# Let self-attention of batch b start before cross-attention of batch b-1 has finished

A Trainium2 kernel in Tile, reviewed for correctness before it was run.

## The reference

~~~python
import numpy as np
import jax
import jax.numpy as jnp
def _softmax(x, axis=-1):
    return jax.nn.softmax(x, axis=axis)
def _gelu(x):
    return jax.nn.gelu(x, approximate=True)
def _silu(x):
    return jax.nn.silu(x)
def _sigmoid(x):
    return jax.nn.sigmoid(x)
def _layernorm(x, axis=-1, eps=1e-05):
    m = jnp.mean(x, axis=axis, keepdims=True)
    v = jnp.var(x, axis=axis, keepdims=True)
    return (x - m) / jnp.sqrt(v + eps)
def _scatter_add(tgt, idx, src, axis=0):
    return tgt.at[idx].add(src)
def _segment_sum(src, seg, n):
    return jax.ops.segment_sum(src, seg, n)
kernel_name = 'mk_decoder_postln_d1_seqx_r4_fb9617'
def setup_inputs(seed: int=0):
    np.random.seed(seed)
    _w = jnp.asarray
    def _rec_inputs():
        import jax
        import jax.numpy as jnp
        _rk = jax.random.key(seed)
        x = -0.0002928 + 1 * jax.random.normal(jax.random.fold_in(_rk, 1), (8, 256, 512), jnp.float32)
        _lenS = 256 - jax.random.randint(jax.random.fold_in(_rk, 7), (8,), 0, max(1, 256 // 4) + 1, jnp.int32)
        _lenS2 = 256 - jax.random.randint(jax.random.fold_in(_rk, 8), (8,), 0, max(1, 256 // 4) + 1, jnp.int32)
        _ctx_2048P = jax.random.normal(jax.random.fold_in(_rk, 11), (8, 16, 512), jnp.float32)
        _ctx_2048c = jax.random.dirichlet(jax.random.fold_in(_rk, 511), 0.3 * jnp.ones((16,), jnp.float32), (8, 256))
        _ctx_2048t = jnp.einsum('bsk,bkd->bsd', _ctx_2048c, _ctx_2048P)
        _ctx_2048t = _ctx_2048t * jax.lax.rsqrt(jnp.mean(jnp.square(_ctx_2048t)) + 1e-12) * 0.953939
        ctx_2048 = -1.39393e-06 + 0.999914 * (_ctx_2048t + 0.3 * jax.random.normal(jax.random.fold_in(_rk, 611), (8, 256, 512), jnp.float32))
        return (x, ctx_2048)
    x, ctx_2048 = _rec_inputs()
    def _L0_attn_setup():
        import jax, jax.numpy as jnp
        import numpy as np
        NUM_HEADS = 16
        CHUNK = 128
        def _bitlinear(x, w, b):
            w_scale = jnp.maximum(jnp.mean(jnp.abs(w)), 1e-05)
            w_norm = w / w_scale
            w_q = jax.lax.stop_gradient(jnp.sign(w_norm) - w_norm) + w_norm
            x_scale = jnp.maximum(jnp.max(jnp.abs(x), axis=-1, keepdims=True), 1e-05)
            x_norm = x / x_scale * 127.0
            x_q = jax.lax.stop_gradient(jnp.round(x_norm) - x_norm) + x_norm
            return jnp.einsum('...i,oi->...o', x_q, w_q) * (x_scale * w_scale / 127.0) + b
        def _rmsnorm(x, w, eps=1e-06):
            return x * jax.lax.rsqrt(jnp.mean(x * x, axis=-1, keepdims=True) + eps) * w
        key = jax.random.key(seed)
        ks = jax.random.split(key, 8)
        B, N, C = (2, 1024, 512)
        def w(k, shape):
            return jax.random.normal(k, shape, jnp.float32) * 0.02
        return {'x': jax.random.normal(ks[0], (B, N, C), jnp.float32), 'qkv_w': w(ks[1], (3 * C, C)), 'qkv_b': w(ks[2], (3 * C,)), 'gate_w': w(ks[3], (C, C)), 'gate_b': w(ks[4], (C,)), 'proj_w': w(ks[5], (C, C)), 'proj_b': w(ks[6], (C,)), 'norm_w': jnp.ones((C,), jnp.float32)}
    _L0_attn_all = _L0_attn_setup()
    _L0_attn_in = {k: v for k, v in _L0_attn_all.items() if k in ('qkv_w', 'qkv_b', 'gate_w', 'gate_b', 'proj_w', 'proj_b', 'norm_w')}
    del _L0_attn_all
    def _L0_xattn_setup():
        import jax, jax.numpy as jnp
        import numpy as np
        HID = 512
        H = 32
        HK = 8
        G = H // HK
        D = HID // H
        T = 256
        W_ATT = 64
        W_SSM = 64
        def _heads(x, n):
            B, Tt, _ = x.shape
            return x.reshape(B, Tt, n, D).transpose(0, 2, 1, 3)
        def _attend(q, k, v):
            pos = jnp.arange(T)
            rel = pos[None, :] - pos[:, None]
            slopes = jnp.power(2.0, -8.0 * jnp.arange(H, dtype=jnp.float32) / H)
            alibi = slopes[:, None, None] * rel.astype(jnp.float32)
            bias = jnp.concatenate([alibi, alibi], axis=-1)
            delta = -rel
            ssm_mask = (delta >= 0) & (delta < W_SSM)
            att_mask = (delta >= 0) & (delta < W_ATT)
            mask = jnp.concatenate([ssm_mask, att_mask], axis=-1)
            scores = jnp.einsum('bhqd,bhkd->bhqk', q, k) / np.sqrt(D).astype(np.float32)
            scores = scores + bias[None]
            scores = jnp.where(mask[None, None], scores, -jnp.inf)
            wei = jax.nn.softmax(scores, axis=-1)
            return jnp.einsum('bhqk,bhkd->bhqd', wei, v)
        key = jax.random.key(seed)
        ks = jax.random.split(key, 8)
        s = lambda fan_in: 1.0 / np.sqrt(fan_in)
        return {'hidden_states': jax.random.normal(ks[0], (2, T, HID), jnp.float32), 'ssm_states': jax.random.normal(ks[1], (2, T, HID), jnp.float32), 'Wq': jax.random.normal(ks[2], (2 * HID, HID), jnp.float32) * s(2 * HID), 'Wk': jax.random.normal(ks[3], (HID, HK * D), jnp.float32) * s(HID), 'Wv': jax.random.normal(ks[4], (HID, HK * D), jnp.float32) * s(HID), 'Wsk': jax.random.normal(ks[5], (HID, HK * D), jnp.float32) * s(HID), 'Wsv': jax.random.normal(ks[6], (HID, HK * D), jnp.float32) * s(HID), 'Wo': jax.random.normal(ks[7], (HID, HID), jnp.float32) * s(HID)}
    _L0_xattn_all = _L0_xattn_setup()
    _L0_xattn_in = {k: v for k, v in _L0_xattn_all.items() if k in ('Wq', 'Wk', 'Wv', 'Wsk', 'Wsv', 'Wo')}
    del _L0_xattn_all
    def _L0_ffn_setup():
        import jax, jax.numpy as jnp
        import numpy as np
        B, S, D_IN, D_OUT, E, R = (4, 512, 512, 512, 8, 16)
        SCALING = 32.0 / 16.0
        key = jax.random.key(seed)
        ks = jax.random.split(key, 7)
        return {'x': jax.random.normal(ks[0], (B, S, D_IN), jnp.float32), 'base_w': jax.random.normal(ks[1], (D_OUT, D_IN), jnp.float32) * 0.02, 'base_b': jax.random.normal(ks[2], (D_OUT,), jnp.float32) * 0.02, 'router_w': jax.random.normal(ks[3], (E, D_IN), jnp.float32) * 0.02, 'router_b': jax.random.normal(ks[4], (E,), jnp.float32) * 0.02, 'lora_A': jax.random.normal(ks[5], (E, D_IN, R), jnp.float32) * 0.02, 'lora_B': jax.random.normal(ks[6], (E, R, D_OUT), jnp.float32) * 0.02}
    _L0_ffn_all = _L0_ffn_setup()
    _L0_ffn_in = {k: v for k, v in _L0_ffn_all.items() if k in ('base_w', 'base_b', 'router_w', 'router_b', 'lora_A', 'lora_B')}
    del _L0_ffn_all
    return {'x': x, 'ctx_2048': ctx_2048, 'L0_attn_qkv_w': _L0_attn_in['qkv_w'], 'L0_attn_qkv_b': _L0_attn_in['qkv_b'], 'L0_attn_gate_w': _L0_attn_in['gate_w'], 'L0_attn_gate_b': _L0_attn_in['gate_b'], 'L0_attn_proj_w': _L0_attn_in['proj_w'], 'L0_attn_proj_b': _L0_attn_in['proj_b'], 'L0_attn_norm_w': _L0_attn_in['norm_w'], 'L0_xattn_Wq': _L0_xattn_in['Wq'], 'L0_xattn_Wk': _L0_xattn_in['Wk'], 'L0_xattn_Wv': _L0_xattn_in['Wv'], 'L0_xattn_Wsk': _L0_xattn_in['Wsk'], 'L0_xattn_Wsv': _L0_xattn_in['Wsv'], 'L0_xattn_Wo': _L0_xattn_in['Wo'], 'L0_ffn_base_w': _L0_ffn_in['base_w'], 'L0_ffn_base_b': _L0_ffn_in['base_b'], 'L0_ffn_router_w': _L0_ffn_in['router_w'], 'L0_ffn_router_b': _L0_ffn_in['router_b'], 'L0_ffn_lora_A': _L0_ffn_in['lora_A'], 'L0_ffn_lora_B': _L0_ffn_in['lora_B']}
def reference(x, ctx_2048, L0_attn_qkv_w, L0_attn_qkv_b, L0_attn_gate_w, L0_attn_gate_b, L0_attn_proj_w, L0_attn_proj_b, L0_attn_norm_w, L0_xattn_Wq, L0_xattn_Wk, L0_xattn_Wv, L0_xattn_Wsk, L0_xattn_Wsv, L0_xattn_Wo, L0_ffn_base_w, L0_ffn_base_b, L0_ffn_router_w, L0_ffn_router_b, L0_ffn_lora_A, L0_ffn_lora_B):
    import jax
    import jax.numpy as jnp
    def _L0_attn_ref(x, qkv_w, qkv_b, gate_w, gate_b, proj_w, proj_b, norm_w):
        import jax, jax.numpy as jnp
        import numpy as np
        NUM_HEADS = 16
        CHUNK = 128
        def _bitlinear(x, w, b):
            w_scale = jnp.maximum(jnp.mean(jnp.abs(w)), 1e-05)
            w_norm = w / w_scale
            w_q = jax.lax.stop_gradient(jnp.sign(w_norm) - w_norm) + w_norm
            x_scale = jnp.maximum(jnp.max(jnp.abs(x), axis=-1, keepdims=True), 1e-05)
            x_norm = x / x_scale * 127.0
            x_q = jax.lax.stop_gradient(jnp.round(x_norm) - x_norm) + x_norm
            return jnp.einsum('...i,oi->...o', x_q, w_q) * (x_scale * w_scale / 127.0) + b
        def _rmsnorm(x, w, eps=1e-06):
            return x * jax.lax.rsqrt(jnp.mean(x * x, axis=-1, keepdims=True) + eps) * w
        B, N, C = x.shape
        H, L = (NUM_HEADS, CHUNK)
        D = C // H
        scale = D ** (-0.5)
        qkv = _bitlinear(x, qkv_w, qkv_b).reshape(B, N, 3, H, D)
        q, k, v = (qkv[:, :, 0], qkv[:, :, 1], qkv[:, :, 2])
        g = jax.nn.sigmoid(_bitlinear(x, gate_w, gate_b)).reshape(B, N, H, D)
        nc = N // L
        def chunks(t):
            return t.reshape(B, nc, L, H, D).transpose(1, 0, 2, 3, 4)
        qc, kc, vc, gc = map(chunks, (q, k, v, g))
        def step(kv_state, inp):
            qi, ki, vi, gi = inp
            attn = jax.nn.softmax(jnp.einsum('blhd,blgd->blhg', qi, ki) * scale, axis=-1)
            local = jnp.einsum('blhg,blgd->blhd', attn, vi)
            recur = jnp.einsum('blhd,bhde->blhe', qi, kv_state)
            decay = jnp.mean(gi, axis=1)[..., None]
            kv_update = jnp.einsum('blhd,blhe->bhde', ki, vi)
            return (kv_state * decay + kv_update, local + recur)
        kv0 = jnp.zeros((B, H, D, D), x.dtype)
        _, out = jax.lax.scan(step, kv0, (qc, kc, vc, gc))
        out = out.transpose(1, 0, 2, 3, 4).reshape(B, N, C)
        return _bitlinear(_rmsnorm(out, norm_w), proj_w, proj_b)
    def _L0_xattn_ref(hidden_states, ssm_states, Wq, Wk, Wv, Wsk, Wsv, Wo):
        import jax, jax.numpy as jnp
        import numpy as np
        HID = 512
        H = 32
        HK = 8
        G = H // HK
        D = HID // H
        T = 256
        W_ATT = 64
        W_SSM = 64
        def _heads(x, n):
            B, Tt, _ = x.shape
            return x.reshape(B, Tt, n, D).transpose(0, 2, 1, 3)
        def _attend(q, k, v):
            pos = jnp.arange(T)
            rel = pos[None, :] - pos[:, None]
            slopes = jnp.power(2.0, -8.0 * jnp.arange(H, dtype=jnp.float32) / H)
            alibi = slopes[:, None, None] * rel.astype(jnp.float32)
            bias = jnp.concatenate([alibi, alibi], axis=-1)
            delta = -rel
            ssm_mask = (delta >= 0) & (delta < W_SSM)
            att_mask = (delta >= 0) & (delta < W_ATT)
            mask = jnp.concatenate([ssm_mask, att_mask], axis=-1)
            scores = jnp.einsum('bhqd,bhkd->bhqk', q, k) / np.sqrt(D).astype(np.float32)
            scores = scores + bias[None]
            scores = jnp.where(mask[None, None], scores, -jnp.inf)
            wei = jax.nn.softmax(scores, axis=-1)
            return jnp.einsum('bhqk,bhkd->bhqd', wei, v)
        B = hidden_states.shape[0]
        q = _heads(jnp.concatenate([ssm_states, hidden_states], axis=-1) @ Wq, H)
        k = _heads(hidden_states @ Wk, HK)
        v = _heads(hidden_states @ Wv, HK)
        ssm_k = _heads(ssm_states @ Wsk, HK)
        ssm_v = _heads(ssm_states @ Wsv, HK)
        rep = lambda x: jnp.repeat(x, G, axis=1)
        kcat = jnp.concatenate([rep(ssm_k), rep(k)], axis=2)
        vcat = jnp.concatenate([rep(ssm_v), rep(v)], axis=2)
        o = _attend(q, kcat, vcat)
        o = o.transpose(0, 2, 1, 3).reshape(B, T, HID)
        return o @ Wo
    def _L0_ffn_ref(x, base_w, base_b, router_w, router_b, lora_A, lora_B):
        import jax, jax.numpy as jnp
        import numpy as np
        B, S, D_IN, D_OUT, E, R = (4, 512, 512, 512, 8, 16)
        SCALING = 32.0 / 16.0
        b, s, d_in = x.shape
        n = b * s
        e = lora_A.shape[0]
        d_out = lora_B.shape[-1]
        result = jnp.einsum('bsd,od->bso', x, base_w) + base_b
        logits = jnp.einsum('bsd,ed->bse', x, router_w) + router_b
        probs = jax.nn.softmax(logits.astype(jnp.float32), axis=-1)
        top_vals, top_idx = jax.lax.top_k(probs, 2)
        top_vals = top_vals / jnp.sum(top_vals, axis=-1, keepdims=True)
        top_vals = top_vals.astype(x.dtype)
        flat_idx = top_idx.reshape(n, 2)
        flat_val = top_vals.reshape(n, 2)
        gate = jnp.zeros((n, e), x.dtype).at[jnp.arange(n)[:, None], flat_idx].set(flat_val)
        xf = x.reshape(n, d_in)
        mid = jnp.einsum('nd,edr->ner', xf, lora_A)
        mid = mid * gate[:, :, None]
        lora_out = jnp.einsum('ner,erd->nd', mid, lora_B)
        return result + SCALING * lora_out.reshape(b, s, d_out)
    x = _layernorm(x + _L0_attn_ref(x, L0_attn_qkv_w, L0_attn_qkv_b, L0_attn_gate_w, L0_attn_gate_b, L0_attn_proj_w, L0_attn_proj_b, L0_attn_norm_w), axis=-1)
    x = _layernorm(x + _L0_xattn_ref(x, ctx_2048, L0_xattn_Wq, L0_xattn_Wk, L0_xattn_Wv, L0_xattn_Wsk, L0_xattn_Wsv, L0_xattn_Wo), axis=-1)
    x = _layernorm(x + _L0_ffn_ref(x, L0_ffn_base_w, L0_ffn_base_b, L0_ffn_router_w, L0_ffn_router_b, L0_ffn_lora_A, L0_ffn_lora_B), axis=-1)
    return x
_drawn_inputs = setup_inputs
def setup_inputs(seed=0):
    import zlib
    import numpy as np
    out = dict(_drawn_inputs(seed))
    spreads = {'L0_attn_norm_w': (1.0, 0.2)}
    factors = {'L0_attn_proj_b': 2.808, 'L0_ffn_base_b': 3.17, 'L0_ffn_router_b': 6.094}
    for name, (base, spread) in spreads.items():
        noise = np.random.default_rng([zlib.crc32(name.encode()), seed]).standard_normal(out[name].shape)
        drawn = base * np.exp(spread * noise) if base else spread * noise
        out[name] = jnp.asarray(drawn.astype(out[name].dtype))
    for name, factor in factors.items():
        out[name] = (out[name] * factor).astype(out[name].dtype)
    return out
~~~

## The kernel before

This version passed the check below.

~~~python
from contextlib import ExitStack
import concourse.bass as bass
import concourse.tile as tile
from concourse import mybir
from concourse.masks import make_identity
from concourse._compat import with_exitstack
F32 = mybir.dt.float32
BF16 = mybir.dt.bfloat16
U32 = mybir.dt.uint32
AF = mybir.ActivationFunctionType
ALU = mybir.AluOpType
AX = mybir.AxisListType
P = 128
C = 512
KC = C // P
H1, D1 = 16, 32
H2, HK, G2, D2, W2 = 32, 8, 4, 16, 64
NKB = 4
E, R = 8, 16
SCALING = 32.0 / 16.0
LN_EPS = 1e-5
RMS_EPS = 1e-6
ROUND = 1.5 * 2.0**23
MASKED = -1e30
@with_exitstack
def decoder_kernel(
    ctx: ExitStack,
    tc: tile.TileContext,
    x: bass.AP,
    ctxT: bass.AP,
    qkv_wT: bass.AP,
    qkv_b: bass.AP,
    proj_wT: bass.AP,
    proj_b: bass.AP,
    norm_w: bass.AP,
    wq: bass.AP,
    wk: bass.AP,
    wv: bass.AP,
    wsk: bass.AP,
    wsv: bass.AP,
    wo: bass.AP,
    base_wT: bass.AP,
    base_b: bass.AP,
    mid_w: bass.AP,
    router_b: bass.AP,
    lora_b: bass.AP,
    out: bass.AP,
):
    nc = tc.nc
    B, T, _ = x.shape
    NT = T // P
    const = ctx.enter_context(tc.tile_pool(name="const", bufs=1))
    psum = ctx.enter_context(tc.tile_pool(name="psum", bufs=2, space=bass.MemoryType.PSUM))
    def mm_tile(name):
        return psum.tile([P, C], F32, tag="mm", name=name, bufs=2)
    def tr_tile(name, dt=F32):
        return psum.tile([P, KC, P], dt, tag="mm", name=name, bufs=2)
    def sc_tile(name):
        return psum.tile([P, 2, C], F32, tag="sc", name=name, bufs=2)
    def mm(out, left, right, **how):
        tc.keep_in_program_order(nc.tensor.matmul(out, left, right, **how))
    def tr(out, src, by):
        tc.keep_in_program_order(nc.tensor.transpose(out, src, by))
    ident = const.tile([P, P], F32, name="ident")
    make_identity(nc, ident)
    ident_h = const.tile([P, P], BF16, name="ident_h")
    nc.vector.tensor_copy(ident_h, ident)
    ones = const.tile([P, P], F32, name="ones")
    nc.vector.memset(ones, 1.0)
    neg_half = const.tile([P, 1], F32, name="neg_half")
    nc.vector.memset(neg_half, -0.5)
    def row_tile(src, n, name):
        t = const.tile([P, n], F32, name=name)
        nc.scalar.dma_start(t, src.to_broadcast([P, n]))
        return t
    wqkv = const.tile([P, KC, 3 * C], BF16, name="wqkv")
    wproj = const.tile([P, KC, C], BF16, name="wproj")
    def bit_weights(pool, src, dst, name):
        n = src.shape[1] // C
        sums = const.tile([P, n], F32, name=f"{name}_sums")
        for i in range(n):
            w = pool.tile([P, KC, C], F32, tag="stage", name=f"{name}_{i}")
            nc.sync.dma_start(
                w, src[:, i * C : (i + 1) * C].rearrange("(k p) o -> p k o", p=P)
            )
            nc.vector.tensor_reduce(
                sums[:, i : i + 1], w, AX.XY, ALU.add, apply_absolute_value=True
            )
            nc.scalar.activation(dst[:, :, i * C : (i + 1) * C], w, AF.Sign)
        total = mm_tile(f"{name}_total")
        for i in range(n):
            mm(total[:, 0:1], ones, sums[:, i : i + 1], start=(i == 0), stop=(i == n - 1))
        scale = const.tile([P, 1], F32, name=f"{name}_scale")
        nc.vector.tensor_scalar(
            scale, total[:, 0:1], 1.0 / (src.shape[0] * src.shape[1]), 1e-5, ALU.mult, ALU.max
        )
        nc.vector.tensor_scalar(scale, scale, 1.0 / 127.0, None, ALU.mult)
        return scale
    xin = ctx.enter_context(tc.tile_pool(name="xin", bufs=2))
    x_tiles, c_tiles = {}, {}
    def load_x(b):
        x_tiles[b] = xin.tile([P, NT, C], F32, tag="x", name=f"x_{b}")
        nc.sync.dma_start(x_tiles[b], x[b].rearrange("(c p) d -> p c d", p=P))
    def load_ctx(b):
        c_tiles[b] = xin.tile([P, KC, T], F32, tag="ctx", name=f"ctx_{b}", bufs=1)
        nc.sync.dma_start(
            c_tiles[b], ctxT[:, b * T : (b + 1) * T].rearrange("(k p) t -> p k t", p=P)
        )
    load_x(0)
    load_ctx(0)
    load_x(1)
    with tc.tile_pool(name="stage", bufs=2) as stage:
        qkv_scale = bit_weights(stage, qkv_wT, wqkv, "qkv")
        proj_scale = bit_weights(stage, proj_wT, wproj, "proj")
    qkv_bias = row_tile(qkv_b, 3 * C, "qkv_bias")
    proj_bias = row_tile(proj_b, C, "proj_bias")
    norm_row = row_tile(norm_w, C, "norm_row")
    def load_w(src, name):
        k, n = src.shape[0] // P, src.shape[1]
        t = const.tile([P, k, n], F32, name=name)
        nc.scalar.dma_start(t, src.rearrange("(k p) n -> p k n", p=P))
        return t
    wq_sb = load_w(wq, "wq_sb")
    wk_sb, wv_sb = load_w(wk, "wk_sb"), load_w(wv, "wv_sb")
    wsk_sb, wsv_sb = load_w(wsk, "wsk_sb"), load_w(wsv, "wsv_sb")
    wo_sb = load_w(wo, "wo_sb")
    base_sb = load_w(base_wT, "base_sb")
    mid_sb = load_w(mid_w, "mid_sb")
    lora_sb = const.tile([P, C], F32, name="lora_sb")
    nc.scalar.dma_start(lora_sb, lora_b)
    base_bias = row_tile(base_b, C, "base_bias")
    router_bias = row_tile(router_b, E, "router_bias")
    experts = const.tile([P, E], F32, name="experts")
    nc.gpsimd.iota(
        experts, [[1, E]], base=0, channel_multiplier=0, allow_small_or_imprecise_dtypes=True
    )
    parity = const.tile([P, 2], F32, name="parity")
    nc.vector.tensor_reduce(
        parity, ident.rearrange("p (g s d) -> p s g d", s=2, d=D2), AX.XY, ALU.add
    )
    slope_row = const.tile([1, H2], F32, name="slope_row")
    for gp in range(2):
        for kv in range(HK):
            for g2 in range(2):
                i = (gp * HK + kv) * 2 + g2
                h = kv * G2 + 2 * gp + g2
                nc.any.memset(slope_row[:, i : i + 1], 2.0 ** (-8.0 * h / H2))
    slope = const.tile([H2, 1], F32, name="slope")
    nc.sync.dma_start(slope, slope_row)
    def split3(parts, src, scratch, sign=1.0):
        nc.scalar.activation(parts[0], src, AF.Copy, scale=sign)
        nc.vector.scalar_tensor_tensor(
            scratch, src, sign, parts[0], ALU.mult, ALU.subtract
        )
        nc.gpsimd.tensor_copy(parts[1], scratch)
        nc.gpsimd.tensor_tensor(parts[2], scratch, parts[1], ALU.subtract)
    qb_rows = W2 + 6
    q_left = const.tile([qb_rows, P], BF16, name="q_left")
    nc.vector.memset(q_left, 0.0)
    for g2 in range(2):
        nc.vector.tensor_copy(q_left[0:W2, g2 * W2 : (g2 + 1) * W2], ident[0:W2, 0:W2])
        cols = q_left[W2:qb_rows, g2 * W2 : (g2 + 1) * W2]
        nc.gpsimd.memset(cols, 1.0)
        if g2 == 0:
            nc.gpsimd.affine_select(
                cols, cols, [[0, W2]], ALU.is_ge, 0.0, base=2, channel_multiplier=-1
            )
        else:
            nc.gpsimd.affine_select(
                cols, cols, [[0, W2]], ALU.is_ge, 0.0, base=-3, channel_multiplier=1
            )
    q_right = const.tile([qb_rows, 2, 4, 2, 2, P], BF16, name="q_right")
    q_mask = q_right[0:W2].rearrange("q a r p j (s k) -> q (a r p) j s k", s=2)
    nc.gpsimd.memset(q_mask, 0.0)
    nc.gpsimd.affine_select(
        q_mask,
        q_mask,
        [[0, 16], [W2, 2], [0, 2], [1, W2]],
        ALU.is_ge,
        MASKED,
        base=-1,
        channel_multiplier=-1,
    )
    nc.gpsimd.affine_select(
        q_mask,
        q_mask,
        [[0, 16], [-W2, 2], [0, 2], [-1, W2]],
        ALU.is_ge,
        MASKED,
        base=W2,
        channel_multiplier=1,
    )
    with tc.tile_pool(name="alibi", bufs=1) as alibi:
        keys = alibi.tile([H2, 2, 2, W2], F32, name="keys")
        nc.gpsimd.iota(
            keys,
            [[W2, 2], [0, 2], [1, W2]],
            base=0,
            channel_multiplier=0,
            allow_small_or_imprecise_dtypes=True,
        )
        nc.vector.tensor_scalar(keys, keys, slope, None, ALU.mult)
        parts = alibi.tile([H2, 3, 2, 2, W2], BF16, name="key_parts")
        rest = alibi.tile([H2, 2, 2, W2], F32, name="key_rest")
        split3([parts[:, i] for i in range(3)], keys, rest)
        for g2 in range(2):
            for i in range(3):
                row = W2 + 3 * g2 + i
                nc.sync.dma_start(
                    q_right[row : row + 1].rearrange("o a r p j k -> o (a r p) (j k)"),
                    parts[g2:H2:2, i].rearrange("h j s k -> h (j s k)"),
                )
        k_rows = 99
        k_left = const.tile([k_rows, P], BF16, name="k_left")
        for s in range(2):
            nc.vector.tensor_copy(k_left[0:W2, s * W2 : (s + 1) * W2], ident[0:W2, 0:W2])
        nc.vector.memset(k_left[W2 : W2 + 32], 1.0)
        nc.gpsimd.iota(
            k_left[96:k_rows],
            [[0, 2], [1, W2]],
            base=0,
            channel_multiplier=0,
            allow_small_or_imprecise_dtypes=True,
        )
        k_rights = [
            const.tile([k_rows, 2, H2, W2], BF16, name=f"k_right_{i}") for i in range(2)
        ]
        first = k_rights[0]
        nc.gpsimd.memset(first[0:W2], 0.0)
        nc.gpsimd.affine_select(
            first[0:W2, 0],
            first[0:W2, 0],
            [[0, H2], [1, W2]],
            ALU.is_ge,
            MASKED,
            base=0,
            channel_multiplier=-1,
        )
        nc.gpsimd.affine_select(
            first[0:W2, 1],
            first[0:W2, 1],
            [[0, H2], [-1, W2]],
            ALU.is_ge,
            MASKED,
            base=-1,
            channel_multiplier=1,
        )
        nc.vector.memset(first[W2 : W2 + 32], 0.0)
        for times, rows, halves in ((1.0, 96, (0, 1)), (float(W2), 67, (0,))):
            wide = alibi.tile([H2, W2], F32, tag="wide", name=f"wide_{rows}")
            nc.vector.memset(wide, times)
            nc.vector.tensor_scalar(wide, wide, slope, None, ALU.mult)
            wparts = alibi.tile([H2, 3, W2], BF16, tag="wparts", name=f"wparts_{rows}")
            wrest = alibi.tile([H2, W2], F32, tag="wrest", name=f"wrest_{rows}")
            split3([wparts[:, i] for i in range(3)], wide, wrest)
            for i in range(3):
                for half in halves:
                    nc.sync.dma_start(first[rows + i : rows + i + 1, half], wparts[:, i])
        for other_right in k_rights[1:]:
            nc.sync.dma_start(other_right, first)
    vk = const.tile([P, NKB, 2, 4, 2, D2], F32, name="values")
    nc.gpsimd.memset(vk, 0.0)
    one_rows = const.tile([P, 2, 2, D2], F32, name="one_rows")
    nc.vector.memset(one_rows, 0.0)
    for p in range(2):
        nc.vector.memset(one_rows[:, p, p], 1.0)
    same = const.tile([P, P], BF16, name="same")
    nc.gpsimd.memset(same, 1.0)
    other = const.tile([P, C], BF16, name="other")
    nc.gpsimd.memset(other, 0.0)
    for r in range(4):
        for t, fill, pattern in (
            (same, 0.0, [[1, 8], [0, H1]]),
            (other, MASKED, [[0, 4], [1, 8], [0, H1]]),
        ):
            rows = t[32 * r : 32 * r + 32]
            nc.gpsimd.affine_select(
                rows,
                rows,
                pattern,
                ALU.is_equal,
                fill,
                base=0,
                channel_multiplier=-1,
            )
    same_k = const.tile([P, P], BF16, name="same_k")
    nc.gpsimd.tensor_copy(same_k, same)
    ones_h = const.tile([4, P], BF16, name="ones_h")
    nc.vector.memset(ones_h, 1.0)
    for k in range(3):
        nc.sync.dma_start(same_k[8 + k : P : 32], ones_h)
    other_ks = [const.tile([P, C], BF16, name=f"other_k_{i}") for i in range(2)]
    for other_k in other_ks:
        nc.gpsimd.tensor_copy(other_k, other)
    state = const.tile([P, KC, P], F32, name="state")
    nc.gpsimd.memset(state, 0.0)
    work = ctx.enter_context(tc.tile_pool(name="work", bufs=2))
    small = ctx.enter_context(tc.tile_pool(name="small", bufs=4))
    def inv_sqrt(dst, src, mul, add, name):
        t = small.tile([P, 1], F32, tag="var", name=f"{name}_v")
        nc.gpsimd.tensor_scalar(t, src, mul, add, ALU.mult, ALU.add)
        nc.gpsimd.tensor_tensor(dst, t, neg_half, ALU.pow)
    def layer_norm(z, name):
        stats = small.tile([P, 6], F32, tag="stats", name=f"{name}_st")
        nc.vector.bn_stats(stats, z)
        mv = small.tile([P, 2], F32, tag="mv", name=f"{name}_mv")
        nc.vector.bn_aggr(mv, stats)
        rstd = small.tile([P, 1], F32, tag="rstd", name=f"{name}_r")
        inv_sqrt(rstd, mv[:, 1:2], 1.0, LN_EPS, name)
        nc.vector.tensor_scalar(z, z, mv[:, 0:1], rstd, ALU.subtract, ALU.mult)
    def quantize(src, scaled, w_scale, name):
        amax = small.tile([P, 1], F32, tag="amax", name=f"{name}_a")
        nc.vector.tensor_reduce(amax, src, AX.X, ALU.max, apply_absolute_value=True)
        nc.vector.tensor_scalar(amax, amax, 1e-5, None, ALU.max)
        inv = small.tile([P, 1], F32, tag="inv", name=f"{name}_i")
        nc.vector.reciprocal(inv, amax)
        oscale = small.tile([P, 1], F32, tag="oscale", name=f"{name}_s")
        nc.vector.tensor_scalar(oscale, amax, w_scale, None, ALU.mult)
        nc.vector.tensor_scalar(scaled, src, inv, 127.0, ALU.mult, ALU.mult)
        q = work.tile([P, C], BF16, tag="quant", name=f"{name}_q")
        nc.vector.tensor_scalar(q, scaled, ROUND, ROUND, ALU.add, ALU.subtract)
        return q, oscale
    def transpose_rows(dst, src, name):
        tp = tr_tile(name, src.dtype)
        by = ident_h if src.dtype == BF16 else ident
        for k in range(KC):
            tr(tp[:, k, :], src[:, k * P : (k + 1) * P], by)
        nc.scalar.copy(dst, tp)
    done = set()
    def step(length, wait=0.0, banks=(), after=None):
        return length, wait, banks, after
    def weave(threads):
        clock, pairs, turn = 0.0, [0.0, 0.0], 0
        threads = [[thread, next(thread), 0.0] for thread in threads]
        while threads:
            best = None
            for t in threads:
                (length, wait, banks, after), since = t[1:]
                if after is not None and after not in done:
                    continue
                start = max(
                    clock, since + wait, *(pairs[(turn + i) % 2] for i in range(len(banks)))
                )
                if best is None or start < best[0]:
                    best = start, t
            start, t = best
            length, _, banks, _ = t[1]
            clock = start + length
            for drain in banks:
                pairs[turn] = clock + drain
                turn = 1 - turn
            t[1] = next(t[0], None)
            t[2] = clock
            if t[1] is None:
                threads.remove(t)
    x1s, x2s = {}, {}
    def attention(b, c):
        n = f"a{b}_{c}"
        if c:
            yield step(0.0, after=("a_av", b, c - 1))
        elif b:
            yield step(0.0, after=("x", b - 1))
        xc = x_tiles[b][:, c, :]
        q, oscale = quantize(
            xc, work.tile([P, C], F32, tag="xn", name=f"{n}_n", bufs=1), qkv_scale, n
        )
        yield step(0.3, 3.0)
        xqT = work.tile([P, KC, P], BF16, tag="quantT", name=f"{n}_qT")
        transpose_rows(xqT, q, f"{n}_qp")
        yield step(2.7, 1.0)
        qkv = work.tile([P, 3, H1, D1], F32, tag="qkv", name=f"{n}_qkv", bufs=1)
        for i in range(3):
            ps = mm_tile(f"{n}_qkv{i}")
            for kc in range(KC):
                mm(
                    ps,
                    xqT[:, kc, :],
                    wqkv[:, kc, i * C : (i + 1) * C],
                    start=(kc == 0),
                    stop=(kc == KC - 1),
                )
            nc.vector.scalar_tensor_tensor(
                qkv[:, i].rearrange("p h d -> p (h d)"),
                ps,
                oscale,
                qkv_bias[:, i * C : (i + 1) * C],
                ALU.mult,
                ALU.add,
            )
        vg = work.tile([P, 4, 4, D1], F32, tag="vg", name=f"{n}_vg", bufs=1)
        for r in range(4):
            for t in range(4):
                at = 32 * r + 8 * t
                nc.sync.dma_start(vg[:, r, t, :], qkv[at : at + 8, 2])
        qkT = work.tile([P, 2, 32 * H1], F32, tag="qkT", name=f"{n}_qkT", bufs=1)
        for i in range(2):
            nc.vector.transpose(qkT[:, i].rearrange("p (l h) -> p h l", h=H1), qkv[:, i])
        def scores(left, right, of, with_, name):
            pair = [sc_tile(f"{name}{rp}") for rp in range(2)]
            banks = [pair[r // 2][:, r % 2] for r in range(4)]
            rows = [slice(32 * r, 32 * r + 32) for r in range(4)]
            for r in range(4):
                mm(banks[r], left[rows[r]], right[rows[r]], start=True, stop=False)
            for t in range(4):
                cols = slice(t * P, (t + 1) * P)
                for r in range(4):
                    mm(
                        banks[r][:, cols],
                        qkT[rows[r], of, cols],
                        qkT[rows[r], with_, cols],
                        start=False,
                        stop=(t == 3),
                    )
            return pair
        yield step(1.5, 4.0, banks=(1.3, 2.5))
        top = small.tile([P, 4, 4], F32, tag="top", name=f"{n}_top")
        for rp, sc in enumerate(scores(same, other, 0, 1, f"{n}_sc")):
            nc.vector.tensor_reduce(
                top[:, 2 * rp : 2 * rp + 2],
                sc.rearrange("p r (t m) -> p r t m", m=P),
                AX.X,
                ALU.max,
            )
        yield step(0.3, 3.0)
        tp = mm_tile(f"{n}_topT")
        mm(tp[0:16, 0:P], top.rearrange("p r t -> p (r t)"), ident, start=True, stop=True)
        parts = small.tile([16, 3, P], BF16, tag="tparts", name=f"{n}_tparts", bufs=2)
        rest = small.tile([16, P], F32, tag="trest", name=f"{n}_trest", bufs=1)
        split3([parts[:, k] for k in range(3)], tp[0:16, 0:P], rest, -1.0)
        other_k = other_ks[c % 2]
        for k in range(3):
            nc.sync.dma_start(other_k[8 + k : P : 32], parts[:, k])
        qc, kc_, vc = (qkv[:, i].rearrange("p h d -> p (h d)") for i in range(3))
        if c == 0:
            yield step(0.9)
            kv = mm_tile(f"{n}_kv").rearrange("p (j e) -> p j e", e=P)
            for j in range(KC):
                cols = slice(j * P, (j + 1) * P)
                mm(kv[:, j, :], kc_[:, cols], vc[:, cols], start=True, stop=True)
            for r in range(4):
                rows = slice(32 * r, 32 * r + 32)
                nc.scalar.copy(state[rows, :, rows], kv[rows, :, rows])
            yield step(1.5, 4.0, banks=(1.2, 2.3))
        else:
            yield step(0.5)
            qT = work.tile([P, KC, P], F32, tag="qT", name=f"{n}_qT", bufs=1)
            transpose_rows(qT, qc, f"{n}_qTp")
            yield step(1.5, 4.4, banks=(1.2, 2.3))
        prs = []
        for rp, sc in enumerate(scores(same_k, other_k, 1, 0, f"{n}_st")):
            pr = work.tile([P, 2, C], F32, tag="pr", name=f"{n}_pr{rp}")
            nc.scalar.activation(pr, sc, AF.Exp, scale=D1**-0.5)
            prs.append(pr)
        yield step(2.1, 2.6, banks=(1.8,))
        avs = sc_tile(f"{n}_avs")
        for t in range(4):
            cols = slice(t * P, (t + 1) * P)
            for r in range(4):
                mm(
                    avs[32 * r : 32 * r + 32, 0, cols],
                    vg[:, r, t, :],
                    prs[r // 2][:, r % 2, cols],
                    start=True,
                    stop=True,
                )
        for r in range(4):
            mm(
                avs[32 * r : 32 * r + 32, 1],
                ones[:, 0:32],
                prs[r // 2][:, r % 2],
                start=True,
                stop=True,
            )
        o = work.tile([P, H1, D1], F32, tag="o", name=f"{n}_o", bufs=1)
        of = o.rearrange("p h d -> p (h d)")
        nc.vector.transpose(o, avs[:, 0].rearrange("p (l h) -> p h l", h=H1))
        rsum = work.tile([P, H1, D1], F32, tag="xn", name=f"{n}_rsum", bufs=1)
        nc.vector.transpose(rsum, avs[:, 1].rearrange("p (l h) -> p h l", h=H1))
        rs = small.tile([P, H1, 1], F32, tag="rs", name=f"{n}_rs", bufs=2)
        nc.vector.reciprocal(rs, rsum[:, :, 0:1])
        nc.vector.tensor_tensor(o, o, rs.to_broadcast([P, H1, D1]), ALU.mult)
        if c:
            yield step(0.9, 0.5)
            rec = mm_tile(f"{n}_rec").rearrange("p (j e) -> p j e", e=P)
            for j in range(KC):
                mm(rec[:, j, :], qT[:, j, :], state[:, j, :], start=True, stop=True)
            nc.vector.tensor_tensor(of, rec.rearrange("p j e -> p (j e)"), of, ALU.add)
        xn = work.tile([P, C], F32, tag="xn", name=f"{n}_xn", bufs=1)
        ss = small.tile([P, 1], F32, tag="ss", name=f"{n}_ss")
        nc.scalar.activation(xn, of, AF.Square, accum_out=ss)
        rms = small.tile([P, 1], F32, tag="rms", name=f"{n}_rms")
        inv_sqrt(rms, ss, 1.0 / C, RMS_EPS, f"{n}_rms")
        nc.vector.scalar_tensor_tensor(xn, of, rms, norm_row, ALU.mult, ALU.mult)
        q, pscale = quantize(xn, xn, proj_scale, f"{n}_p")
        if c == 0:
            x1s[b] = work.tile([P, NT, C], F32, tag="x1", name=f"x1_{b}")
        z = x1s[b][:, c, :]
        nc.gpsimd.tensor_tensor(z, xc, proj_bias, ALU.add)
        done.add(("a_av", b, c))
        yield step(0.3, 8.0)
        oqT = work.tile([P, KC, P], BF16, tag="quantT", name=f"{n}_pqT")
        transpose_rows(oqT, q, f"{n}_pqp")
        yield step(0.9, 1.0)
        ps = mm_tile(f"{n}_proj")
        for kc in range(KC):
            mm(ps, oqT[:, kc, :], wproj[:, kc, :], start=(kc == 0), stop=(kc == KC - 1))
        nc.vector.scalar_tensor_tensor(z, ps, pscale, z, ALU.mult, ALU.add)
        layer_norm(z, f"{n}_ln")
        if c and b + 2 < B:
            load_x(b + 2)
        done.add(("a", b, c))
    def cross_attention(b):
        n = f"c{b}"
        if b:
            yield step(0.0, after=("x_t", b - 1))
        ct = c_tiles[b]
        xT = work.tile([P, KC, T], F32, tag="xT", name=f"{n}_xT", bufs=1)
        for c in range(NT):
            yield step(0.5, 4.0 if b == 0 else 0.0, after=("a", b, c))
            transpose_rows(xT[:, :, c * P : (c + 1) * P], x1s[b][:, c, :], f"{n}_xTp{c}")
        x1 = x1s.pop(b)
        yield step(3.5, 0.8)
        kT = work.tile([P, 2, NKB, 2, W2], F32, tag="k2T", name=f"{n}_kT", bufs=1)
        ps = mm_tile(f"{n}_k").rearrange("p (s t) -> p s t", t=T)
        for s, (w, src) in enumerate(((wsk_sb, ct), (wk_sb, xT))):
            for kc in range(KC):
                mm(ps[:, s, :], w[:, kc, :], src[:, kc, :], start=(kc == 0), stop=(kc == KC - 1))
        for par in range(2):
            nc.vector.tensor_scalar(
                kT[:, par],
                ps.rearrange("p s (j k) -> p j s k", k=W2),
                parity[:, par : par + 1],
                None,
                ALU.mult,
            )
        qT = work.tile([P, NKB, G2, W2], F32, tag="q2T", name=f"{n}_qT", bufs=1)
        for gp in range(G2 // 2):
            for gi in range(2):
                yield step(3.5)
                g = 2 * gp + gi
                if gi == 0:
                    ps = mm_tile(f"{n}_q{gp}").rearrange("p (g t) -> p g t", t=T)
                for kc in range(2 * KC):
                    mm(
                        ps[:, gi, :],
                        wq_sb[:, kc, g * P : (g + 1) * P],
                        (ct if kc < KC else xT)[:, kc % KC, :],
                        start=(kc == 0),
                        stop=(kc == 2 * KC - 1),
                    )
            nc.scalar.activation(
                qT[:, :, 2 * gp : 2 * gp + 2, :].rearrange("p i g q -> p g i q"),
                ps.rearrange("p g (i q) -> p g i q", q=W2),
                AF.Copy,
                scale=D2**-0.5,
            )
        yield step(4.5, after=("x", b - 1) if b else None)
        ps = mm_tile(f"{n}_v").rearrange("p (j f) -> p j f", f=P)
        for j in range(NKB):
            for s, (w, src) in enumerate(((wsv_sb, ct), (wv_sb, xT))):
                for kc in range(KC):
                    mm(
                        ps[s * W2 : (s + 1) * W2, j, :],
                        src[:, kc, j * W2 : (j + 1) * W2],
                        w[:, kc, :],
                        start=(kc == 0),
                        stop=(kc == KC - 1),
                    )
        for p in range(2):
            nc.scalar.copy(
                vk[:, :, p, :, p, :],
                ps.rearrange("k j (r p d) -> k j r p d", p=2, d=D2)[:, :, :, p, :],
            )
        if b + 1 < B:
            load_ctx(b + 1)
        def put(half_of, parts, which):
            for at in range(2):
                i = 2 * half_of + at
                for j, half in ((i, 0), (i - 1, 1)):
                    if j >= 0 and which(j):
                        for k in range(3):
                            row = k_rights[j % 2][W2 + k : W2 + k + 1, half]
                            nc.sync.dma_start(row, parts[16 * at : 16 * at + 16, k])
        mx = small.tile([P, NKB, 2, HK], F32, tag="mx", name=f"{n}_mx", bufs=2)
        later = None
        def maxima(half_of):
            tp = mm_tile(f"{n}_mxT{half_of}")
            mm(
                tp[0:32, 0:P],
                mx[:, 2 * half_of : 2 * half_of + 2].rearrange("p i g k -> p (i g k)"),
                ident,
                start=True,
                stop=True,
            )
            parts = small.tile([32, 3, P], BF16, tag="parts", name=f"{n}_parts{half_of}", bufs=2)
            rest = small.tile([32, P], F32, tag="rest", name=f"{n}_rest{half_of}", bufs=1)
            split3([parts[:, k] for k in range(3)], tp[0:32, 0:P], rest, -1.0)
            put(half_of, parts, lambda j: j < 2)
            return parts
        for i in range(NKB):
            j0, nk = (i - 1, 4 * W2) if i else (0, 2 * W2)
            for gp in range(2):
                yield step(2.0 if i else 1.2, 1.0 if i + gp == 0 else 0.0, banks=(1.2, 2.3))
                scs = [sc_tile(f"{n}_s{i}{gp}{rp}") for rp in range(2)]
                banks = [
                    scs[r // 2][:, r % 2, 0 : 2 * nk].rearrange("p (a k) -> p a k", k=nk)
                    for r in range(4)
                ]
                for r in range(4):
                    mm(
                        banks[r],
                        q_left,
                        q_right[:, gp, r].rearrange("q p j k -> q p (j k)")[:, :, 4 * W2 - nk :],
                        start=True,
                        stop=False,
                    )
                for r in range(4):
                    rows = slice(32 * r, 32 * r + 32)
                    mm(
                        banks[r],
                        qT[rows, i, 2 * gp : 2 * gp + 2, :].rearrange("k g q -> k (g q)"),
                        kT[rows, :, j0 : i + 1].rearrange("k p j s t -> k p (j s t)"),
                        start=False,
                        stop=True,
                    )
                for rp, sc in enumerate(scs):
                    nc.vector.tensor_reduce(
                        mx[:, i, gp, 4 * rp : 4 * rp + 4].rearrange("p (r a) -> p r a", r=2),
                        sc[:, :, 0 : 2 * nk].rearrange("p r (a k) -> p r a k", a=2),
                        AX.X,
                        ALU.max,
                    )
                if i == 2 and gp == 0:
                    yield step(0.3)
                    maxima(0)
        yield step(0.3, 2.8)
        later = maxima(1)
        avs, ready = {}, []
        def gather(j, p, prs):
            for half in range(2 if j < NKB - 1 else 1):
                if p == 0 and (half or j == 0):
                    avs[j + half] = psum.tile([P, C], F32, tag="av", name=f"{n}_av{j + half}")
                for what in range(2):
                    for r in range(4):
                        mm(
                            avs[j + half][32 * r : 32 * r + 32, what * 256 : (what + 1) * 256],
                            (one_rows[:, p] if what else vk[:, j, p, r]).rearrange(
                                "k p d -> k (p d)"
                            ),
                            prs[r // 2][:, r % 2, half * 256 : half * 256 + 256],
                            start=(p == what == 0 and (half == 1 or j == 0)),
                            stop=(p == what == 1 and half == 0),
                            skip_group_check=True,
                        )
        def average(j):
            av = avs.pop(j)
            rs = work.tile([P, G2, W2], F32, tag="rs2", name=f"{n}_rs{j}", bufs=1)
            nc.vector.reciprocal(rs, av[:, 256:512].rearrange("p (g q) -> p g q", q=W2))
            nc.vector.tensor_tensor(
                oTs[j // 2][:, :, j % 2, :],
                av[:, 0:256].rearrange("p (g q) -> p g q", q=W2),
                rs,
                ALU.mult,
            )
        def project(qb):
            oT = oTs.pop(qb)
            ps = mm_tile(f"{n}_wo{qb}")
            for g in range(G2):
                mm(
                    ps,
                    oT[:, g].rearrange("k i q -> k (i q)"),
                    wo_sb[:, g, :],
                    start=(g == 0),
                    stop=(g == G2 - 1),
                )
            z = x2s[b][:, qb, :]
            nc.vector.tensor_tensor(z, ps, x1[:, qb, :], ALU.add)
            layer_norm(z, f"{n}_ln{qb}")
            done.add(("x", b, qb))
        oTs = {}
        waiting = None
        x2s[b] = work.tile([P, NT, C], F32, tag="x2", name=f"x2_{b}", bufs=1)
        for j in range(NKB):
            nb = 2 if j < NKB - 1 else 1
            for p in range(2):
                yield step(
                    1.0 + nb / 2, 4.5 if j + p == 0 else 0.0, banks=(0.5 + nb / 3, 1.0 + 2 * nb / 3)
                )
                scs = [sc_tile(f"{n}_t{j}{p}{rp}") for rp in range(2)]
                banks = [scs[r // 2][:, r % 2, 0 : nb * 256] for r in range(4)]
                right = k_rights[j % 2].rearrange("k i (a v e) q -> k i a v (e q)", a=2, e=2)
                for r in range(4):
                    mm(
                        banks[r].rearrange("p (i a e) -> p i a e", i=nb, a=2),
                        k_left,
                        right[:, 0:nb, :, 2 * r + p, :],
                        start=True,
                        stop=False,
                    )
                for r in range(4):
                    rows = slice(32 * r, 32 * r + 32)
                    mm(
                        banks[r],
                        kT[rows, p, j].rearrange("k s t -> k (s t)"),
                        qT[rows, j : j + nb].rearrange("k i g q -> k (i g q)"),
                        start=False,
                        stop=True,
                    )
                prs = []
                for rp, sc in enumerate(scs):
                    pr = work.tile([P, 2, C], F32, tag="pr2", name=f"{n}_pr{j}{p}{rp}", bufs=5)
                    nc.scalar.activation(
                        pr[:, :, 0 : nb * 256], sc[:, :, 0 : nb * 256], AF.Exp
                    )
                    prs.append(pr)
                if waiting:
                    yield step(1.8)
                    gather(*waiting)
                    wj, wp, _ = waiting
                    if wp:
                        if wj % 2 == 0:
                            oTs[wj // 2] = work.tile(
                                [P, G2, 2, W2], F32, tag="oT", name=f"{n}_oT{wj // 2}", bufs=1
                            )
                        average(wj)
                waiting = j, p, prs
                if p and j < 2:
                    put(1, later, lambda at: at == j + 2)
            if j == 2:
                yield step(3.5, 1.0, after=("f", b - 1) if b else None)
                project(0)
        done.add(("x_t", b))
        yield step(0.9, 1.3)
        gather(*waiting)
        average(NKB - 1)
        done.add(("x", b))
        yield step(3.5, 3.5)
        project(1)
    def feed_forward(b, c):
        n = f"f{b}_{c}"
        yield step(0.0, after=("x", b, c))
        if c:
            yield step(0.0, after=("f_y", b, 0))
        xc = x2s[b][:, c, :]
        yield step(0.5, 4.0)
        xT = work.tile([P, KC, P], F32, tag="x2T", name=f"{n}_xT", bufs=1)
        transpose_rows(xT, xc, f"{n}_xTp")
        nc.gpsimd.tensor_tensor(xc, xc, base_bias, ALU.add)
        yield step(1.0, 0.8)
        mid = mm_tile(f"{n}_mid")
        for kc in range(KC):
            mm(
                mid[:, 0 : P + E],
                xT[:, kc, :],
                mid_sb[:, kc, :],
                start=(kc == 0),
                stop=(kc == KC - 1),
            )
        lg = small.tile([P, E], F32, tag="lg", name=f"{n}_lg")
        nc.vector.tensor_tensor(lg, mid[:, P : P + E], router_bias, ALU.add)
        ntop = small.tile([P, 1], F32, tag="ntop", name=f"{n}_nt")
        nc.vector.tensor_reduce(ntop, lg, AX.X, ALU.max, negate=True)
        nc.scalar.activation(lg, lg, AF.Exp, bias=ntop)
        best = small.tile([P, 8], F32, tag="best", name=f"{n}_b")
        nc.vector.max(best, lg)
        which = small.tile([P, 8], U32, tag="which", name=f"{n}_w")
        nc.vector.max_index(which, best, lg)
        whichf = small.tile([P, 2], F32, tag="whichf", name=f"{n}_wf")
        nc.vector.tensor_copy(whichf, which[:, 0:2])
        den = small.tile([P, 1], F32, tag="den", name=f"{n}_d")
        nc.vector.tensor_tensor(den, best[:, 0:1], best[:, 1:2], ALU.add)
        nc.vector.reciprocal(den, den)
        wts = small.tile([P, 2], F32, tag="wts", name=f"{n}_wt")
        nc.vector.tensor_scalar(wts, best[:, 0:2], den, SCALING, ALU.mult, ALU.mult)
        gate = small.tile([P, E], F32, tag="gate", name=f"{n}_g")
        nc.vector.tensor_scalar(
            gate, experts, whichf[:, 0:1], wts[:, 0:1], ALU.is_equal, ALU.mult
        )
        gate2 = small.tile([P, E], F32, tag="gate2", name=f"{n}_g2")
        nc.vector.tensor_scalar(
            gate2, experts, whichf[:, 1:2], wts[:, 1:2], ALU.is_equal, ALU.mult
        )
        nc.vector.tensor_tensor(gate, gate, gate2, ALU.add)
        gm = work.tile([P, E, R], F32, tag="gm", name=f"{n}_gm", bufs=1)
        nc.vector.tensor_tensor(
            gm,
            mid[:, 0:P].rearrange("p (e r) -> p e r", r=R),
            gate[:, :, None].to_broadcast([P, E, R]),
            ALU.mult,
        )
        yield step(3.5)
        ps = mm_tile(f"{n}_y")
        for kc in range(KC):
            mm(ps, xT[:, kc, :], base_sb[:, kc, :], start=(kc == 0), stop=False)
        yield step(0.1, 1.0)
        tp = tr_tile(f"{n}_gmTp")
        tr(tp[:, 0, :], gm.rearrange("p e r -> p (e r)"), ident)
        gmT = work.tile([P, P], F32, tag="gmT", name=f"{n}_gmT", bufs=1)
        nc.scalar.copy(gmT, tp[:, 0, :])
        yield step(0.9, 0.5)
        mm(ps, gmT, lora_sb, start=False, stop=True)
        nc.vector.tensor_tensor(xc, ps, xc, ALU.add)
        layer_norm(xc, f"{n}_ln")
        nc.sync.dma_start(out[b, c * P : (c + 1) * P, :], xc)
        done.add(("f_y", b, c))
        if c == NT - 1:
            done.add(("f", b))
    weave(
        [attention(b, c) for b in range(B) for c in range(NT)]
        + [feed_forward(b, c) for b in range(B) for c in range(NT)]
        + [cross_attention(b) for b in range(B)]
    )
def kernel(**inputs):
    import numpy as np
    import concourse.bacc as bacc
    from concourse.bass_utils import run_bass_kernel_spmd
    def get(name):
        return np.asarray(inputs[name])
    ctx = get("ctx_2048")
    lora_a = get("L0_ffn_lora_A")
    host = {
        "x": get("x"),
        "ctxT": ctx.reshape(-1, C).T,
        "qkv_wT": get("L0_attn_qkv_w").T,
        "qkv_b": get("L0_attn_qkv_b")[None],
        "proj_wT": get("L0_attn_proj_w").T,
        "proj_b": get("L0_attn_proj_b")[None],
        "norm_w": get("L0_attn_norm_w")[None],
        "wq": get("L0_xattn_Wq").reshape(2 * C, HK, G2, D2).transpose(0, 2, 1, 3).reshape(2 * C, C),
        "wk": get("L0_xattn_Wk"),
        "wv": get("L0_xattn_Wv"),
        "wsk": get("L0_xattn_Wsk"),
        "wsv": get("L0_xattn_Wsv"),
        "wo": get("L0_xattn_Wo").reshape(HK, G2, D2, C).transpose(1, 0, 2, 3).reshape(C, C),
        "base_wT": get("L0_ffn_base_w").T,
        "base_b": get("L0_ffn_base_b")[None],
        "mid_w": np.concatenate(
            [lora_a.transpose(1, 0, 2).reshape(C, E * R), get("L0_ffn_router_w").T], axis=1
        ),
        "router_b": get("L0_ffn_router_b")[None],
        "lora_b": get("L0_ffn_lora_B").reshape(E * R, C),
    }
    nc = bacc.Bacc("TRN2", target_bir_lowering=False, num_devices=1)
    arrays, args = {}, []
    for name, a in host.items():
        a = np.ascontiguousarray(a)
        arrays[f"in_{name}_dram"] = a
        args.append(
            nc.dram_tensor(
                f"in_{name}_dram", a.shape, mybir.dt.from_np(a.dtype), kind="ExternalInput"
            ).ap()
        )
    args.append(nc.dram_tensor("out_0_dram", host["x"].shape, F32, kind="ExternalOutput").ap())
    with tile.TileContext(nc) as tc:
        decoder_kernel(tc, *args)
    r = run_bass_kernel_spmd(nc, [arrays], core_ids=[0])
    return r.results[0]["out_0_dram"]
~~~

## The change

The change loosens the gate at the head of each `attention(b, 0)` thread. It used to wait for `("x", b - 1)`, which the cross-attention of batch b-1 sets just before its last projection. It now waits for the self-attention of batch b-1, and for the cross-attention of batch b-2, which matches the two `x1` buffers. `weave` can then fill gaps in one batch's cross-attention with the next batch's self-attention, so the tensor engine idles less.

~~~diff
--- before.py
+++ after.py
@@ -355,12 +355,12 @@
                 threads.remove(t)
     x1s, x2s = {}, {}
     def attention(b, c):
         n = f"a{b}_{c}"
-        if c:
-            yield step(0.0, after=("a_av", b, c - 1))
-        elif b:
-            yield step(0.0, after=("x", b - 1))
+        if b > 1 and not c:
+            yield step(0.0, after=("x", b - 2))
+        if b or c:
+            yield step(0.0, after=("a_av", b, c - 1) if c else ("a", b - 1, NT - 1))
         xc = x_tiles[b][:, c, :]
         q, oscale = quantize(
             xc, work.tile([P, C], F32, tag="xn", name=f"{n}_n", bufs=1), qkv_scale, n
         )
~~~

## The check

The check is the build for the chip, then a run in the instruction-level simulator with its race detector on. The run must end, and the outputs must be finite and agree with the reference within bounds. The ways it can end:

A. it passes
B. a data race: two accesses to the same memory (SBUF, PSUM or DRAM) that nothing orders
C. a semaphore race: a wait that different increments can meet, or an increment or clear that is not ordered with a wait and can change what the wait sees
D. deadlock or hang: instructions wait on each other for ever, whether the build finds the cycle, the simulator stops, or the run times out
E. NaN or inf turns up in an output or on the way
F. wrong values: finite, but they differ from the reference by more than the check allows
G. a read of memory that was never written or still holds another tile's data, or an access out of bounds
H. the build refuses the kernel: no space, an operand or instruction that the hardware rules do not allow, or a check of the builder such as low-precision accumulation
I. the chip stops the program with an error

## The review, before the run

The change moves no arithmetic. It changes only the order in which `weave` emits code, so the risks are tile lifetimes and slot counts under the new order.

**Checked and found safe**
- `state`, `other_ks`, and the `xn`, `qkv`, `qkT`, `vg` and `pr` tags: attention threads still run one after another up to `a_av`. The new gate `("a", b - 1, NT - 1)` keeps that across batches.
- `x_tiles`: `load_x(b + 2)` is emitted at the end of `attention(b, 1)`, before `attention(b + 2, 0)` can pass its gates.
- `x1` has two slots. `x1_b` reuses the slot of `x1_{b-2}`, last read in `project(1)` of b-2. That is emitted soon after `("x", b-2)`, while the first write of `x1_b` comes only after the attention scores.
- `vk`, `xT`, `k2T`, `q2T`, `x2`: still gated by `("x", b-1)`, `("x_t", b-1)` and `("f", b-1)`.
- Shapes, dtypes, numerics and initialisation are untouched. Dependencies follow emission order, so no new race is expected.

**PSUM.** `mm` has 2 slots of one bank, `sc` 2 slots of two, and `av` 2 of one. That uses all 8 banks the Trainium skill's PSUM page gives, so `mm` has no spare.

Two users hold an `mm` slot across a yield:
- Cross-attention's `ps = mm_tile(f"{n}_q{gp}")` is held from `gi == 0` to the matmuls of `gi == 1`.
- Feed-forward's `ps = mm_tile(f"{n}_y")` is held until `mm(ps, gmT, lora_sb, ...)`. Before that it needs another slot, for `tr_tile(f"{n}_gmTp")`.

If both are held when that transpose is emitted, it has no slot. `y` cannot be freed without the transpose. `q` cannot be freed without the `gi == 1` matmuls, which `tc.keep_in_program_order` places behind the transpose.

Before the change, the q projections of batch b came after all of `attention(b)`, which itself waited for `("x", b-1)`. Feed-forward b-1 was long finished. Now `attention(1)` completes during cross-attention 0, so cross-attention 1 starts at `x_t` and meets feed-forward 0.

**Tracing `weave` by its own numbers** (`project(0)` of batch 0 emitted at 182.07):
- `("x", 0)` at 194.57. `attention(2, 0)` passes both gates and its first step can start at 197.57.
- Feed-forward (0,0) holds `y` from 193.67 and frees it at 196.57, with only short transposes in between. This is fine.
- Cross 1 emits k at 200.07. Cross 0 emits `project(1)` at 203.87. `attention(2, 0)` emits qkv at 206.57.
- Feed-forward (0,1) passes its gates at 206.57. Cross 1 emits q0/gi0 at 210.07 and q0/gi1 at 213.57.
- `attention(2, 0)` emits scores at 215.07. Feed-forward (0,1) emits transposes at 215.57.
- Cross 1 emits q1/gi0 at 219.07. **One slot is held.**
- `attention(2, 0)` emits topT at 219.37 and kv at 220.27. Feed-forward emits `mid` at 221.27. All three pass through the other slot.
- At 221.27 feed-forward's `step(3.5)` ties with q1/gi1. `start < best[0]` is strict and feed-forward threads come before cross threads, so `y` is emitted at 224.77. **Both slots are held.**
- At 224.77 `attention(2, 0)` is ready (220.27 + 4.0 = 224.27). It goes first and runs to 226.27, using only `sc`.
- At 226.27 feed-forward's `step(0.1, 1.0)` (ready at 225.77) ties with q1/gi1 and wins again. It emits the `gmTp` transpose, a third `mm` tile, ahead of q1/gi1.

The cycle is closed: `gmTp` waits for a slot, `q1` waits behind `gmTp`, and `y` waits for `gmTp`. At these steps neither thread waits on the other through `done`, and the `banks` model counts only `sc` pairs, so `weave` does not see it.

The place that deserves least trust is the pair of `mm` slots shared by `{n}_q1`, `{n}_y` and `{n}_gmTp`. The forecast rests on the program-order constraint being hard.

Chances: A 8%, B 1%, C 1%, D 86%, E 0.5%, F 1.5%, G 1%, H 0.5%, I 0.5%.

Forecast: D

## The result

The version deadlocked.

~~~text
DeadlockException: Deadlock detected!
Tile ctx_2_2013 (needed by I-2014, InstDMACopy from kernel.py::106) is waiting for a slot of tag 'ctx' of pool 'xin' (bufs=1); all of that tag's slots are held by ctx_1_907.
Tile x_4_2341 (needed by I-2342, InstDMACopy from kernel.py::103) is waiting for a slot of tag 'x' of pool 'xin' (bufs=2); all of that tag's slots are held by x_2_713, x_3_1320.
Tile x1_3_2974 (needed by I-2975, InstTensorTensor from kernel.py::498) is waiting for a slot of tag 'x1' of pool 'work' (bufs=2); all of that tag's slots are held by x1_1_994, x1_2_1953.
Tile f0_1_gmTp_1894 (needed by I-1895, InstMatmult from kernel.py::63) is waiting for a slot of tag 'mm' of pool 'psum' (bufs=2); all of that tag's slots are held by c1_q1_1806, f0_1_y_1863.
If the tiles on a line above must be live at the same time, raise bufs= for their tag or give some of them another tag.
  line 854, in kernel: with tile.TileContext(nc) as tc:
~~~

## The repair

A later version passed the same check. Against the failing version:

~~~diff
--- before.py
+++ after.py
@@ -534,23 +534,20 @@
                 ALU.mult,
             )
         qT = work.tile([P, NKB, G2, W2], F32, tag="q2T", name=f"{n}_qT", bufs=1)
-        for gp in range(G2 // 2):
-            for gi in range(2):
-                yield step(3.5)
-                g = 2 * gp + gi
-                if gi == 0:
-                    ps = mm_tile(f"{n}_q{gp}").rearrange("p (g t) -> p g t", t=T)
-                for kc in range(2 * KC):
-                    mm(
-                        ps[:, gi, :],
-                        wq_sb[:, kc, g * P : (g + 1) * P],
-                        (ct if kc < KC else xT)[:, kc % KC, :],
-                        start=(kc == 0),
-                        stop=(kc == 2 * KC - 1),
-                    )
+        for g in range(G2):
+            yield step(3.5)
+            ps = mm_tile(f"{n}_q{g}")[:, 0:T]
+            for kc in range(2 * KC):
+                mm(
+                    ps,
+                    wq_sb[:, kc, g * P : (g + 1) * P],
+                    (ct if kc < KC else xT)[:, kc % KC, :],
+                    start=(kc == 0),
+                    stop=(kc == 2 * KC - 1),
+                )
             nc.scalar.activation(
-                qT[:, :, 2 * gp : 2 * gp + 2, :].rearrange("p i g q -> p g i q"),
-                ps.rearrange("p g (i q) -> p g i q", q=W2),
+                qT[:, :, g, :],
+                ps.rearrange("p (i q) -> p i q", q=W2),
                 AF.Copy,
                 scale=D2**-0.5,
             )
@@ -788,16 +785,15 @@
             gate[:, :, None].to_broadcast([P, E, R]),
             ALU.mult,
         )
-        yield step(3.5)
-        ps = mm_tile(f"{n}_y")
-        for kc in range(KC):
-            mm(ps, xT[:, kc, :], base_sb[:, kc, :], start=(kc == 0), stop=False)
-        yield step(0.1, 1.0)
+        yield step(0.1, 4.0)
         tp = tr_tile(f"{n}_gmTp")
         tr(tp[:, 0, :], gm.rearrange("p e r -> p (e r)"), ident)
         gmT = work.tile([P, P], F32, tag="gmT", name=f"{n}_gmT", bufs=1)
         nc.scalar.copy(gmT, tp[:, 0, :])
-        yield step(0.9, 0.5)
+        yield step(4.4, 0.5)
+        ps = mm_tile(f"{n}_y")
+        for kc in range(KC):
+            mm(ps, xT[:, kc, :], base_sb[:, kc, :], start=(kc == 0), stop=False)
         mm(ps, gmT, lora_sb, start=False, stop=True)
         nc.vector.tensor_tensor(xc, ps, xc, ALU.add)
         layer_norm(xc, f"{n}_ln")
~~~

## Which parts matter

Each of these was run through the same check:

- only the part of the repair at lines 537 to 553 (from `for gp in range(G2 // 2):`) of the failing version: passed the check

## Why

**The fault.** Two threads each keep a PSUM tile of tag `mm` open across a `yield`, and that tag has `bufs=2`.

- Cross-attention allocates `ps = mm_tile(f"{n}_q{gp}")` under `if gi == 0:`. The scalar copy that empties it is emitted only after the `gi == 1` matmuls, one `yield step(3.5)` later.
- Feed-forward allocates `ps = mm_tile(f"{n}_y")`, yields, then needs another `mm` tile for `tr_tile(f"{n}_gmTp")`. It closes `y` only with `mm(ps, gmT, lora_sb, start=False, stop=True)`, whose operand comes out of that transpose.

Both lines were already there in the passing version. The new gate lets self-attention of batch 1 run during cross-attention of batch 0. Cross-attention 1 can then start at `("x_t", 0)` and reach its q projections while feed-forward (0,1) is still active.

**The message.** `f0_1_gmTp_1894` waits for a slot of `mm`, held by `c1_q1_1806` and `f0_1_y_1863`. The numbers rise in the order q1, y, gmTp, which fits the order traced in the review: first half of q1, then `y`, then the transpose.

The transpose needs a slot. `q1` would free one after its second half, but `tc.keep_in_program_order` puts that half behind the transpose on the tensor engine. `y` would free one after `mm(ps, gmT, ...)`, which needs the transpose. The circle is closed.

The other three lines follow from the stalled tensor engine. `ctx_1` still has the rest of cross-attention 1's projections to serve. `x1_1` is last read by `project(1)` of that thread. `x_2` is read and `x1_2` is written by self-attention of batch 2, which has matmuls behind the blocked transpose; `x1_2` is later read by cross-attention 2 as well.

**The repair.** The part at lines 537 to 553, run alone, passed. It gives each `g` its own `mm_tile(f"{n}_q{g}")`, and emits its eight matmuls and its copy with no `yield` between. Cross-attention then never holds an `mm` slot across a `yield`.

Only `y` can still be held. One feed-forward at a time reaches it, because `("f_y", b, 0)` and `("f", b - 1)` order them. Every other user of the tag has its tile filled and emptied within one turn, so the second slot can drain. This cures the cycle. Its price is four allocations and four copies instead of two, each using half a bank.

The feed-forward part allocates `y` after the transpose, so `y` is no longer held across a `yield`. It is not needed for the pass. By the code it should also break this circle on its own, since only one cross-attention at a time is between its q halves; not run.

The tool's hint to raise `bufs=` does not fit here: `mm` takes 2 banks, `sc` 4 and `av` 2, which is all 8.

**Not settled.** The message does not name the instruction that would have freed `c1_q1`; that it is the second half of q1 is read from the code. That the other three lines are only consequences rests on the code and on the partial run, which passed without touching those tags.

## On a chip

The build refuses the kernel, so nothing reaches a chip. The circle is real all the same: the Trainium skill's TensorE page says matmuls start and complete in program order, so a tensor queue stopped at that transpose would wait for ever; this rests on that page and on the code, and no chip run is shown.

## The review in hindsight

The review was right, down to the three tiles. The deciding step was to list the tiles of a full tag that stay open across a `yield`: "Two users hold an `mm` slot across a yield". It then asked what each needs before it can close. The trace of `weave` turned that possibility into a forecast. At "221.27 feed-forward's `step(3.5)` ties with q1/gi1", both start times equal `clock`, so the strict `start < best[0]` and the order of the thread list settle the tie.

One real flaw: the trace begins from "`project(0)` of batch 0 emitted at 182.07" without showing how that time was reached. A reader cannot check the absolute times. The tool's output confirms the tiles and the order of their numbers, not the times.

## What to carry to other kernels

When a change lets threads overlap that used to run apart, list every tile of a small tag that stays open across a hand-over point, and what each still needs before it can close. If the open tiles can fill the tag while one of them needs another slot of that same tag, and the engine keeps program order, an interleaving can deadlock: check whether the code can emit that request ahead of the instructions that close the other open tiles. Where possible, allocate, fill and empty such a tile within one turn, and check that the tiles still held across a hand-over leave a slot of the tag free for any request that can be emitted before they close; here that meant at most one held of two. Check a scheduling model for which resources it counts: here `banks` covered only the `sc` pairs.
